# A change to a kernel

A Trainium2 kernel in raw Bass. Each change is traced through the code before it is run; then its result is given, and at the end why.

## The inputs

From the reference program:

~~~python
kernel_name = 'mk_sandwich_d1_jaxref_r8_1c7572'
~~~

The reference program's inputs, by name, type and shape:

~~~text
L0_attn_hidden_states: float32 [2, 1024, 128]
L0_attn_W_basis: float32 [64, 128]
L0_attn_W_v: float32 [128, 128]
L0_attn_b_v: float32 [128]
L0_attn_W_o: float32 [128, 128]
L0_attn_b_o: float32 [128]
L0_ffn_gate_w: float32 [64, 128]
L0_ffn_gate_bias: float32 [64]
L0_ffn_Wg: float32 [64, 88, 128]
L0_ffn_Wu: float32 [64, 88, 128]
L0_ffn_Wd: float32 [64, 128, 88]
L0_ffn_Sg: float32 [176, 128]
L0_ffn_Su: float32 [176, 128]
L0_ffn_Sd: float32 [128, 176]
~~~

## The kernel

This version passes the check below. Parts that the changes do not touch are left out, as marked.

~~~python
from contextlib import ExitStack
import numpy as np
import concourse.bass as bass
from concourse import mybir
F32 = mybir.dt.float32
F32R = mybir.dt.float32r
BF16 = mybir.dt.bfloat16
I32 = mybir.dt.int32
U32 = mybir.dt.uint32
ACT = mybir.ActivationFunctionType
ALU = mybir.AluOpType
AX = mybir.AxisListType
P = 128
# ... lines 14 to 21 left out
PACK = 8
PER_CHUNK = P // PACK
def build(nc, x, w_basis_t, w_v, b_v, w_o_t, b_o, gate_w_t, gate_bias, w_experts, w_shared_up,
          w_shared_down, out):
    batches, seq, C = x.shape
    R = w_basis_t.shape[1]
    TILES = batches * seq // P
    QUADS = TILES // 4
    QPB = seq // 512
    TPB = seq // P
    ROUNDS, SETS = w_experts.shape[0], w_experts.shape[1]
    SHARED, _, TWO_S = w_shared_up.shape
    SROWS = TWO_S // 2
    REST = SHARED * SROWS - P
# ... lines 36 to 38 left out
    E = EXPERTS
    GE = E // GROUPS
    assert C == P and QPB == 2 and SETS * PER_CHUNK == E and QUADS == 4
    SPARSE = (0, 1)
    DENSE = (2, 3)
    ST = 4 * len(SPARSE)
    CHOSEN = TOP_GROUPS * GE // 4
    HID = ROUNDS * PACK
    UNIT_TILES = 2
    PAIR_TILES = (ST * P * CHOSEN + E * (P - 1)) // P
    BURST = -(-PAIR_TILES // UNIT_TILES)
# ... lines 50 to 55 stand in the diff
    out_tiles = out.rearrange("b (t p) c -> p (b t) c", p=P)
    pair_x = nc.dram_tensor("pair_x", [PAIR_TILES * P, C], F32, kind="Internal").ap()
    pair_y = nc.dram_tensor("pair_y", [PAIR_TILES * P, C], F32, kind="Internal").ap()
    with ExitStack() as ctx:
# ... lines 60 to 66 left out
        ps = ctx.enter_context(nc.psum_tensor("ps", [P, 8, 512], F32))
        ident = sb("ident", [P, P])
        center = sb("center", [P, P])
        x_sb = sb("x_sb", [P, TILES, C])
# ... lines 71 to 122 left out
        vals = sb_early("vals", [P, TILES, C + 4])
# ... lines 124 to 158 left out
        marks = sb_early("marks", [P, ST, E], BF16)
        before = sb_early("before", [P, P], BF16)
        ones = sb_early("ones", [P, P], BF16)
        tile_before = sb_early("tile_before", [E, E], BF16)
        through = sb_early("through", [E, E], BF16)
        factor = sb_early("factor", [E, 2], BF16)
        tile_no = sb_early("tile_no", [E, P])
        tile_start = sb_early("tile_start", [E, ST])
        over = sb_early("over", [E, ST])
        tiles_of = sb_early("tiles_of", [E, 1], BF16)
        passed = sb_early("passed", [E, P], BF16)
# ... lines 170 to 184 left out
        s_x = [sem(f"x_loaded{q}") for q in range(QUADS)]
# ... lines 186 to 205 left out
        s_llo = sem("lat_lo_ready")
# ... lines 207 to 227 left out
        s_sc = sem("scores_ready")
# ... lines 229 to 237 left out
        s_rt = sem("route_t_ready")
# ... lines 239 to 261 left out
        s_out = sem("out_stored")
# ... lines 263 to 267 left out
        s_tiles = sem("tiles_counted")
        s_rank = sem("ranks_psum")
        s_slots = sem("slots_ready")
        s_place = sem("places_ready")
        s_end = sem("tile_ends_psum")
        s_pass = sem("passed_ready")
        s_unit = sem("unit_table_psum")
        s_tab = sem("unit_table_ready")
        s_ysh = sem("shared_y_kept")
# ... lines 277 to 299 left out
        def stage(name):
            if name[0] in "ACNT" and len(name) == 3:
                return name[0], int(name[1]), int(name[2])
            return name[0], int(name[1:]), 0
# ... lines 304 to 352 stand in the diff
        NORMS = [("S", 0)] + [st[:2] for st in POOL_ORDER if st[0] in "SDX"]
        VARIANCES = [st[:2] for st in DVE_ORDER if st[0] in "SX"]
# ... lines 355 to 361 stand in the diff
        def buffer_of(what, q):
            return q % 2 + (0 if what == "S" else 2)
        FIRST = [(q, c, False) for q in range(QUADS) for c in range(SHARED)]
        FIRST += [(q, c, True) for q in DENSE for c in range(SETS)]
# ... lines 366 to 380 left out
        PER_ROUND = len(DENSE) * SETS
        ALL_STEPS = STEPS0 + ROUNDS * PER_ROUND
        LAG = 2
        DEEP = 4
        WD = 2 * P
        def gate_bank(k):
            return 4 if k % 2 == 0 else 2
        LAST_S = ALL_STEPS - PER_ROUND
        LAST = [(q, c, 0, 512 if q == DENSE[0] else 256)
                for pair in ((0, 1), (2, 3)) for q in DENSE for c in pair]
        LAST += [(DENSE[1], c, 256, 256) for c in range(SETS)]
        UNITS = [(q, 0, 4) for q in DENSE[:-1]] + [(DENSE[-1], lo, 2) for lo in (0, 2)]
# ... lines 393 to 400 left out
        ACT_TAIL = stages(
            "Z0 Z1 R3 K7 Z2 Z3 Z4 Z5 Z6 Z7 O0 Z8 Z9 O1 Z10 Z11 P0 Y1 Y2 "
        )
        DVE_TAIL = stages(
            "W6 Z0 Z1 V6 R3 Z2 K7 Z3 V7 Z4 C0 Z5 Z6 Z7 Z8 S0 Z9 N0 Z10 Z11 O2 N1 N2 "
        )
        POOL_TAIL = stages("Y0 ")
# ... lines 408 to 411 left out
        def step_of(r, k):
            return r * PER_ROUND + STEPS0 + k
# ... lines 414 to 428 left out
                engine.wait_ge(s_wlo, n + 1 - SETS)
        def x_parts(q):
            if q in SPARSE:
                return xs_hi, xs_lo, 512 * q
            return x_hi, x_lo, 512 * dense_at(q)
        ROUND_STEPS = [(r, k) for r in range(1, ROUNDS - 1) for k in range(PER_ROUND)]
        WEIGH_AT = {(BURST_AFTER + 1) * PER_ROUND + 7 + 5 * t: t for t in range(ST - 1)}
        HALVE_AT = {at + 1: t for at, t in WEIGH_AT.items()}
        SUM_AT = {at + 2: t for at, t in WEIGH_AT.items()}
        MOMENTS_AT = {at + 3: t for at, t in WEIGH_AT.items()}
        FINISH_AT = {at + 5: t for at, t in WEIGH_AT.items()}
        block = ctx.enter_context(nc.Block())
        @block.sync
        def _(sp):
            for n in range(2):
                sp.dma_start(x_sb[:, n, :], x_tiles[:, n, :]).then_inc(s_x0[n], 16)
            for half in range(2):
# ... lines 446 to 452 stand in the diff
            load_quad(2)
            load_quad(3)
            own = P - SROWS
            ups = [w_shared_up[c].rearrange("h (g n) -> h g n", g=2) for c in range(SHARED)]
            full = sh_raw[:, 0, 0:WD].rearrange("p (g n) -> p g n", g=2)
            sp.dma_start(full[:, :, 0:SROWS], ups[0]).then_inc(s_shl, 16)
            sp.dma_start(full[:, :, SROWS:P], ups[1][:, :, 0:own]).then_inc(s_shl, 16)
            sp.dma_start(sh_raw[0:SROWS, 0, WD:WD + P], w_shared_down[0]).then_inc(s_shl, 16)
            sp.dma_start(sh_raw[SROWS:P, 0, WD:WD + P],
                         w_shared_down[1, 0:own]).then_inc(s_shl, 16)
            sp.dma_start(sh_raw[:, 1, 0:REST], ups[1][:, 1, own:SROWS]).then_inc(s_shl, 16)
            sp.dma_start(sh_raw[:, 1, GATE_AT:GATE_AT + REST],
                         ups[1][:, 0, own:SROWS]).then_inc(s_shl, 16)
            sp.dma_start(sh_raw[0:REST, 1, WD:WD + P],
                         w_shared_down[1, own:SROWS]).then_inc(s_shl, 16)
            for n in range(2 * SETS):
                sp.dma_start(w_raw[:, n, :], w_experts[n // SETS, n % SETS]).then_inc(s_wl[n], 16)
            sp.wait_ge(s_zero, 1)
            for n in range(PAIR_TILES // 8):
                sp.dma_start(pair_x[8 * P * n:8 * P * n + 8 * P].rearrange("(p a) c -> p (a c)", a=8),
                             zero[:]).then_inc(s_fill, 16)
            def late_weights():
# ... lines 475 to 478 left out
                for k in range(PACK):
                    for c in range(0, SETS, 2):
                        e = PER_CHUNK * c
                        rows = w_experts[:, c:c + 2, :, WD:WD + P].rearrange(
# ... lines 483 to 486 left out
            def load_late(n):
                for _ in range(min(n, len(late))):
                    done = LATE - len(late)
                    if done >= 3:
                        sp.wait_ge(s_late[done % 3], 16 * (done // 3))
                    to, src = late.pop(0)
                    sp.dma_start(to, src).then_inc(s_late[done % 3], 16)
            def load_pairs(g):
                if g >= 4:
                    sp.wait_ge(s_pxp, 2 * (g - 4) + 2)
# ... lines 497 to 499 left out
            def reload(n):
                old = n - 2 * SETS
                sp.wait_ge(s_whi, old + 1)
                wait_w_lo(sp, old)
                sp.wait_ge(s_down, last_user(old) + 1)
                sp.dma_start(w_raw[:, n % (2 * SETS), :], w_experts[n // SETS, n % SETS]
                             ).then_inc(s_wl[n % (2 * SETS)], 16)
            BEFORE = (BURST_AFTER + 3) * SETS
            for n in range(2 * SETS, BEFORE):
                if n == BEFORE - 3:
                    load_late(len(late))
                    for k in range(CHOSEN):
                        sp.wait_ge(s_scat[k], 16 * ST)
# ... lines 513 to 515 left out
                if n == 2 * SETS:
                    sp.wait_ge(s_fill, 16 * (PAIR_TILES // 8))
                    sp.wait_ge(s_rw, SETS * len(DENSE))
                    sp.wait_ge(s_tab, 1)
                    sp.wait_ge(s_ysh, 2)
                    sp.wait_ge(s_slots, ST)
                load_late(3)
            load_pairs(4)
            for u in range(BURST):
                g = (u + 9) // 2
                if u % 2 == 1 and g < PAIR_TILES // 4:
                    load_pairs(g)
                sp.wait_ge(s_po, u + 1)
                sp.dma_start(pair_y[2 * P * u:2 * P * u + 2 * P].rearrange("(t p) c -> p t c", p=P),
                             pair_out[:, u % 4]).then_inc(s_ps[u % 4], 16)
            for n in range(BEFORE, ROUNDS * SETS):
# ... lines 532 to 543 stand in the diff
            g = nc.gpsimd
            steps = [0]
            def link(ins):
                steps[0] += 1
                ins.then_inc(s_pool, 1)
                pool.wait_ge(s_pool, steps[0])
# ... lines 550 to 555 left out
            link(g.memset(vals[:, :, C:C + 4], (EPS * C) ** 0.5))
            g.affine_select(out=ident[:], in_=ident[:], compare_op=ALU.not_equal, fill=1.0, base=0,
                            pattern=[[-1, P]], channel_multiplier=1)
            link(g.affine_select(out=mask_f[:], in_=mask_f[:], compare_op=ALU.is_ge,
                            fill=MASKED, base=0, pattern=[[-1, P]], channel_multiplier=1))
# ... lines 561 to 563 left out
            def make_select():
                link(g.memset(sel_f[:], 0.0))
                for base in (0, -E):
                    link(g.affine_select(out=sel_f[:], in_=sel_f[:], compare_op=ALU.not_equal,
                                         fill=ROUTED_SCALE, base=base, channel_multiplier=1,
# ... lines 569 to 571 left out
            def make_rank_constants():
# ... lines 573 to 579 left out
                for c in range(1, SETS):
                    link(g.affine_select(out=factor[:, 0:1], in_=factor[:, 0:1],
                                         compare_op=ALU.not_equal, fill=float(PACK + P),
                                         base=1 - PER_CHUNK * c, pattern=[[0, 1]],
# ... lines 584 to 588 left out
                g.affine_select(out=through[:], in_=through[:], compare_op=ALU.is_ge, fill=0.0,
                                base=0, pattern=[[1, E]], channel_multiplier=-1)
                g.affine_select(out=factor[:], in_=factor[:], compare_op=ALU.is_gt, fill=0.0,
                                base=E - 1, pattern=[[0, 2]], channel_multiplier=-1)
# ... lines 593 to 596 left out
            def scatter(n):
                t, half = n // 4, n % 4
                if n == 0:
                    pool.wait_ge(s_fill, 16 * (PAIR_TILES // 8))
                    pool.wait_ge(s_xn2, len(SPARSE))
                if half == 0:
                    pool.wait_ge(s_slots, t + 1)
# ... lines 604 to 619 left out
            def inv_sqrt_sparse(t):
                pool.wait_ge(s_fvar, t + 1)
                own = slice(t % 2, t % 2 + 1)
# ... lines 623 to 625 left out
            def low_part(q):
                pool.wait_ge(s_x2, q + 1)
                pool.wait_ge(s_xhi, q + 1)
                hi, lo, at = x_parts(q)
# ... lines 630 to 735 left out
        def _(act):
# ... lines 737 to 743 left out
            def keep_latent(q):
                own = slice(512 * q, 512 * q + 512)
                act.wait_ge(s_lat, q + 1)
                a.copy(lat_hi[:, own], ps[:, 1, :]).then_inc(s_lhi, 1)
                act.wait_ge(s_lhi, q + 1)
                a.activation(lat_hl[0:R, own], lat_hi[0:R, own], ACT.Identity,
# ... lines 750 to 756 left out
            def norm_x1(q):
                if q >= 1:
                    act.wait_ge(s_x2p, q)
                scale(NORMS.index(("X", q)), 2 + q % 2, lambda t: x1_sb[:, 4 * q + t, :],
# ... lines 761 to 769 left out
                                 accum_out=att_var[:, q % 2, 2 * h + t:2 * h + t + 1])
                a.copy(att[:, q % 2, 2 * h:2 * h + 2, :], bank[:, :, 0:C]).then_inc(s_att, 1)
            def exp_rows_of(q, r):
                k = 4 * q + r
# ... lines 774 to 781 stand in the diff
            def keep_turn(q, n):
                act.wait_ge(s_etp, TURNS.index((q, n)) + 1)
                src, dst = turn_of(q, n)
                if 4 * q + n // 2 >= 2:
# ... lines 786 to 795 left out
            def keep_logits(q):
# ... lines 797 to 799 left out
                a.activation(scores[:, q % 2].rearrange("p t e -> p (t e)"), ps[:, 1, 0:4 * E],
                             ACT.Tanh, scale=0.5).then_inc(s_sc, 1)
# ... lines 802 to 820 left out
            def gate(k, s, w=512):
# ... lines 822 to 851 left out
            for n in range(2, 4):
                a.dma_start(x_sb[:, n, :], x_tiles[:, n, :]).then_inc(s_x0[n], 16)
# ... lines 854 to 858 left out
            a.dma_start(bo_sb[:], b_o.to_broadcast([P, C])).then_inc(s_bol, 16)
# ... lines 860 to 863 left out
            for what, q, n in ACT_ORDER:
# ... lines 865 to 897 left out
                elif what == "O":
                    act.wait_ge(s_down, SHARED * q + SHARED)
                    a.copy(y_t[:, q, :], ps[:, acc_bank(q), :]).then_inc(s_ysh, 1)
# ... lines 901 to 958 left out
        def _(dve):
            v = nc.vector
            steps = [0]
            def link(ins):
                steps[0] += 1
                ins.then_inc(s_dve, 1)
                dve.wait_ge(s_dve, steps[0])
            def statistics(k, src, loaded=None, n=4):
# ... lines 967 to 973 left out
                link(ins)
# ... lines 975 to 978 left out
            def flat(t3):
                return t3.rearrange("p a b -> p (a b)")
            def latent_lo(q):
                own = slice(512 * q, 512 * q + 512)
                dve.wait_ge(s_lhi, q + 1)
                link(v.tensor_tensor(lat_lo[:, own], ps[:, 1, :], lat_hi[:, own], ALU.subtract))
                v.tensor_scalar(lat_hl[R:2 * R, own], lat_lo[R:2 * R, own], SCALE, None,
# ... lines 986 to 993 stand in the diff
                                AX.X, ALU.max, negate=True).then_inc(s_max, 1)
            def norm_x0():
                dve.wait_ge(s_dev0, 1)
                v.reciprocal(rstd[:, 0], first_dev[:, 0:4]).then_inc(s_rstd, 1)
                dve.wait_ge(s_rstd, 1)
                for t in range(4):
                    ins = v.tensor_scalar(xn[:, 0, t, :], x_sb[:, t, :], mv[:, 0, t, 0:1],
                                          rstd[:, 0, t:t + 1], ALU.subtract, ALU.mult)
                    ins.then_inc(s_xn0, 1)
            def add_attention(q):
                k = 2 + q % 2
                dve.wait_ge(s_rstd, NORMS.index(("D", q)) + 1)
                for t in range(4):
                    ins = v.scalar_tensor_tensor(
                        out=x1_sb[:, 4 * q + t, :], in0=att[:, q % 2, t, 0:C],
                        scalar=rstd[:, k, t:t + 1], in1=x_sb[:, 4 * q + t, :],
# ... lines 1010 to 1012 left out
            def route_lo(q):
                dve.wait_ge(s_rthi, dense_at(q) + 1)
                low = route_t[E:P, :]
                tt(low, ps[E:P, 1, :], low, ALU.subtract).then_inc(s_rt, 1)
            def sigmoid_of_tanh(q):
                dve.wait_ge(s_sc, q + 1)
                own = scores[:, q % 2]
                v.tensor_scalar(own, own, 0.5, 0.5, ALU.mult, ALU.add).then_inc(s_sig, 1)
# ... lines 1021 to 1063 left out
            def center_rows(n):
                dve.wait_ge((s_wvl, s_bol)[n], (16 * 3, 16)[n])
                rows = (wo_sb, bo_sb)[n]
                link(v.bn_stats(wo_stats[:, n, :], rows[:]))
                link(v.bn_aggr(wo_mean[:, n, :], wo_stats[:, n, :]))
                v.tensor_scalar(rows[:], rows[:], wo_mean[:, n, 0:1], None,
                                ALU.subtract).then_inc((s_woc, s_boc)[n], 1)
            def keep_values(q):
                dve.wait_ge(s_vp, q + 1)
                dve.wait_ge(s_bias, 1)
                v.tensor_tensor(vals[:, 4 * q:4 * q + 4, 0:C],
                                ps[:, 7, :].rearrange("p (t c) -> p t c", t=4),
                                bo_sb[:, :].unsqueeze(1).to_broadcast([P, 4, C]),
                                ALU.add).then_inc(s_v, 1)
            def weigh(k, s, q, group, lo=0, w=512):
# ... lines 1079 to 1081 left out
                v.tensor_tensor(up_w[:, k % 2, 0:w], ps[:, gate_bank(k) + 1, 0:w],
                                route_w[:, group, 512 * dense_at(q) + lo:512 * dense_at(q) + lo + w],
# ... lines 1084 to 1090 left out
                                ALU.mult).then_inc(s_hid, 1)
            def mark(q):
                v.tensor_scalar(marks[:, 4 * q:4 * q + 4, :], left[:, :, 0:E], TAKEN, None,
                                ALU.is_equal).then_inc(s_mark, 1)
# ... lines 1095 to 1107 stand in the diff
                    ins = v.max(chosen[:, t, :], place[:, t, :])
                link(ins)
# ... lines 1110 to 1120 stand in the diff
                v.tensor_copy(unit_at[:, 0:2, 1, :], down[:, 0:2, :])
                v.tensor_copy(unit_at[:, 2:, 1, :], down).then_inc(s_tab, 1)
            def pair_weights(i):
                t = i // 3
                if i == 0:
                    dve.wait_ge(s_route, len(SPARSE))
                if i % 3 == 0:
                    link(tt(found[:], place[:, t, :].unsqueeze(1).to_broadcast([P, CHOSEN, E]),
                            chosen[:, t, :].unsqueeze(2).to_broadcast([P, CHOSEN, E]), ALU.is_equal))
                elif i % 3 == 1:
                    link(tt(found[:], found[:],
                            weights[:, t, :].unsqueeze(1).to_broadcast([P, CHOSEN, E]), ALU.mult))
                else:
                    link(v.tensor_reduce(pair_w[:, t, :], found[:], AX.X, ALU.add))
                if i + 1 == 3 * ST:
# ... lines 1136 to 1143 left out
            def pair_hidden(u):
# ... lines 1145 to 1147 left out
                bank = ps[:, 2 + u % 2, :].rearrange("p (t n) -> p t n", t=UNIT_TILES)
# ... lines 1149 to 1169 left out
            def sum_pairs(t):
                b, own = t % 3, t % 2
# ... lines 1172 to 1175 left out
                tt(total[:, own, :], picked[:, b, 0], picked[:, b, 1], ALU.add).then_inc(s_red, 1)
            def moments(t):
                own = t % 2
# ... lines 1179 to 1183 left out
                v.bn_aggr(f_mv[:, own, :], f_stats[:, own, :]).then_inc(s_fvar, 1)
            def finish(t):
                own = t % 2
# ... lines 1187 to 1189 left out
                tt(x_sb[:, t, :], total[:, own, :], x1_sb[:, t, :], ALU.add).then_inc(s_fy, 1)
            for what, q, n in DVE_ORDER:
                if what == "S":
                    if q:
                        dve.wait_ge(s_x[q], 16)
# ... lines 1195 to 1240 left out
                elif what == "Z":
                    rows = REST if is_rest(q) else P
# ... lines 1243 to 1272 left out
            for what, k, _ in DVE_TAIL:
                if what == "Z":
                    q, c, lo, w = LAST[k]
# ... lines 1276 to 1287 left out
                elif what == "C":
                    load = (ROUNDS * SETS - 1) % (2 * SETS)
                    dve.wait_ge(s_wl[load], 16 * len(range(load, ROUNDS * SETS, 2 * SETS)))
                    rows = w_raw[:, load, WD:WD + P]
# ... lines 1292 to 1306 left out
                elif what == "N":
                    q, first, n = UNITS[k]
# ... lines 1309 to 1314 left out
                    for t in range(n):
                        tile = 4 * q + first + t
                        ins = v.scalar_tensor_tensor(
# ... lines 1318 to 1323 left out
        def _(pe):
            t_ = nc.tensor
            def bank_free(at, kinds, last):
                st = stage_before(at, kinds)
                if st:
                    pe.wait_ge(last[st[0]], (dense_at(st[1]) if st[0] == "G" else st[1]) + 1)
            def bank0_free(at):
                found = [st for st in PE_ORDER[:at]
                         if st[0] in "PE" or (st[0] == "T" and turn_bank(*st[1:]) == 0)]
# ... lines 1333 to 1340 left out
            def wait_turn(q, n):
                pe.wait_ge(s_eta, TURNS.index((q, n)) + 1)
            def turn_xn(q, at):
# ... lines 1344 to 1346 left out
                for t in range(4):
                    if q == 0:
                        pe.wait_ge(s_xn0, t + 1)
                    mm = t_.transpose(ps[:, 0, P * t:P * t + P], xn[:, q % 2, t, :], ident[:])
                mm.then_inc(s_xn_tp, 1)
            def bank7_free(at):
                st = stage_before(at, "VC")
                if st:
                    what, q, r = st
                    if what == "C":
                        pe.wait_ge(s_att, 2 * q + r // 2 + 1)
# ... lines 1358 to 1364 stand in the diff
                return users[-1] if users else None
            def banks23_free(at):
                st = banks23_user(at)
                if st and st[0] == "Z":
                    pe.wait_ge(s_hid, st[1] + 1)
                elif st and st[0] == "A":
                    pe.wait_ge(s_exp, 4 * st[1] + st[2] + 1)
                elif st:
                    pe.wait_ge(s_rw, SETS * dense_at(st[1]) + 2 * st[2] + 2)
            def latent(q, at):
# ... lines 1375 to 1377 left out
                bank1_free(at)
                t_.matmul(ps[:, 1, :], wb_sb[:], xn_t[:, q % 2, :], start=True,
                          stop=True).then_inc(s_lat, 1)
            def values(q, at):
                pe.wait_ge(s_xn_t, q + 1)
                pe.wait_ge(s_wvo, 1)
                bank7_free(at)
                for t in range(4):
                    mm = t_.matmul(ps[:, 7, P * t:P * t + P], xn_t[:, q % 2, P * t:P * t + P],
# ... lines 1387 to 1393 stand in the diff
                    banks23_free(at)
                if rows_before(q, r):
                    pe.wait_ge(s_exp, rows_before(q, r))
                pe.wait_ge(s_lhs, q + 1)
                pe.wait_ge(s_llo, q + 1)
                first = rows_bank(q, r)
# ... lines 1400 to 1406 stand in the diff
                mm = t_.matmul(o[:, w - P:w], ident_r[:], mask_rows[:], start=False, stop=True,
                               skip_group_check=True)
                mm.then_inc(s_rows, 1)
            def turn_exp(q, n, at):
                k = 4 * q + n // 2
                m = TURNS.index((q, n))
                pe.wait_ge(s_exp, k + 1)
                if turn_bank(q, n) == 0:
                    bank0_free(at)
                elif m == 0:
                    pe.wait_ge(s_bias, 1)
# ... lines 1418 to 1424 stand in the diff
                mm.then_inc(s_etp, 1)
            def weigh_values(q, r, at):
                pe.wait_ge(s_v, q + 1)
                k = 4 * q + r
                pe.wait_ge(s_eta, turns_through(k))
                if r % 2 == 0:
                    bank7_free(at)
                i = keys_of(q) - 4 + r
# ... lines 1433 to 1439 stand in the diff
                bank0_free(at)
                pe.wait_ge(s_xn2, q + 1)
                for t in range(4):
                    mm = t_.transpose(ps[:, 0, P * t:P * t + P], normed(q, t), ident[:])
                mm.then_inc(s_x2p, 1)
            def logits(q, at):
                bank1_free(at)
# ... lines 1447 to 1449 left out
                for t in range(4):
                    mm = t_.matmul(ps[:, 1, E * t:E * t + E], x2_t[:, P * t:P * t + P], gw_sb[:],
                                   start=True, stop=True)
                mm.then_inc(s_lg, 1)
            def turn_route(q, at):
                bank1_free(at)
                pe.wait_ge(s_route, q + 1)
                for t in range(4):
                    mm = t_.transpose(ps[:, 1, P * t:P * t + P],
                                      route[:, t, :, :].rearrange("p d e -> p (d e)"), ident[:])
                mm.then_inc(s_rtp, 1)
            def spread_route(q, h, at):
                pe.wait_ge(s_const, 2)
                pe.wait_ge(s_rt, dense_at(q) + 1)
# ... lines 1464 to 1494 left out
            def down(s, q, weights_, n, start=False, stop=False, lo=0, w=512):
# ... lines 1496 to 1498 left out
            def last_down(s):
                pe.wait_ge(s_wc, 1)
                pe.wait_ge(s_hid, s + 1)
                for t in range(2):
                    own = slice(P * t, P * t + P)
                    mm = t_.matmul(ps[:, unit_bank(len(UNITS) - 1), own], hid[:, s % DEEP, own], wc[:],
                                   start=False, stop=True, skip_group_check=True)
                mm.then_inc(s_yp, 1)
# ... lines 1507 to 1525 left out
            def first_down(s):
                q, c, routed = FIRST[s]
                starts = not routed and c == 0
                if starts:
# ... lines 1530 to 1536 left out
                    else:
                        pe.wait_ge(s_ysh, 2)
                raw = w_raw[:, c, :] if routed else sh_raw[:, c, :]
                down(s, q, raw, REST if is_rest(s) else P, start=starts,
                     stop=q in SPARSE and c + 1 == SHARED)
# ... lines 1542 to 1571 stand in the diff
                if q == 0:
                    pe.wait_ge(s_tab, 1)
                else:
                    pe.wait_ge(s_ysht, q)
                pe.wait_ge(s_ysh, q + 1)
                for t in range(4):
                    mm = t_.transpose(ps[:, 6, P * t:P * t + P], y_t[:, q, P * t:P * t + P], ident[:])
                mm.then_inc(s_yshp, 1)
            pe.wait_ge(s_const, 1)
            def keep_busy(n):
                for _ in range(n):
                    t_.matmul(ps[:, 6, 0:P], ident[:], ident[:], start=True, stop=True)
            keep_busy(8)
            for at, (what, q, n) in enumerate(PE_ORDER):
# ... lines 1586 to 1589 left out
                elif what == "Q":
                    latent(q, at)
                elif what == "K":
                    pe.wait_ge(s_woc, 1)
                    t_.matmul(ps[:, 7, 0:C], wv_sb[:], wo_sb[:], start=True,
                              stop=True).then_inc(s_wvop, 1)
                    t_.matmul(ps[:, 6, 0:C], bv_sb[:, 0:1].to_broadcast([P, P]), wo_sb[:],
# ... lines 1597 to 1607 left out
                elif what == "G":
# ... lines 1609 to 1611 left out
                elif what == "F":
                    logits(q, at)
                elif what == "Z":
                    first_gate_up(q, at)
# ... lines 1616 to 1621 stand in the diff
                if u % 2 == 0:
                    pe.wait_ge(s_pin[g % 4], 16 * (g // 4 + 1))
                if u >= 1:
                    pe.wait_ge(s_px, u)
                for t in range(UNIT_TILES):
                    mm = t_.transpose(ps[:, 4, P * t:P * t + P],
                                      pair_in[:, g % 4, 2 * (u % 2) + t, :], ident[:])
                mm.then_inc(s_pxp, 1)
            def unit_offsets(i):
                _, at = nc.values_load_multi_w_load_instructions(
                    unit_at[0:1, i].rearrange("p a t -> p (a t)"), engines=[mybir.EngineType.PE],
                    min_val=0, max_val=C * (E - 1),
                    skip_runtime_bounds_check_because="63 rows of 0 or 1, times 8, 128 or 136")
                return at[0:UNIT_TILES], at[UNIT_TILES:]
            def pair_gate_up(u, at):
# ... lines 1637 to 1639 left out
                for t in range(UNIT_TILES):
                    first = nc.s_assert_within(
                        at[t], min_val=0, max_val=WD * (SETS - 1) + PACK * (PER_CHUNK - 1),
                        skip_runtime_bounds_check_because="63 rows of 0 or 1, times 8 or 136")
                    own = gu_w[:, :, bass.ds(first, WD)].rearrange("p r (h n) -> p h r n", h=2)
                    mm = t_.matmul(ps[:, 2 + u % 2, 256 * t:256 * t + 2 * HID],
                                   pair_xt[:, u % 2, P * t:P * t + P],
                                   own[:, :, :, 0:PACK],
                                   start=True, stop=True)
                mm.then_inc(s_pgu, 1)
            def turn_pair_hidden(u):
# ... lines 1651 to 1653 left out
                for t in range(UNIT_TILES):
                    mm = t_.transpose(ps[0:HID, 5, P * t:P * t + P],
                                      pair_h[:, u % 2, t, :], ident[:])
                mm.then_inc(s_php, 1)
            def pair_down(u, at):
# ... lines 1659 to 1663 left out
                rows = down_w[:, :, :].rearrange("k e h -> k (e h)")
                for t in range(UNIT_TILES):
                    mm = t_.matmul(ps[:, pair_bank(u), P * t:P * t + P],
                                   pair_ht[:, u % 2, P * t:P * t + P], rows[:, bass.ds(at[t], C)],
                                   start=True, stop=True)
                mm.then_inc(s_pdn, 1)
# ... lines 1670 to 1675 left out
            def burst(lagged):
# ... lines 1677 to 1683 left out
                pe.wait_ge(s_tab, 1)
# ... lines 1685 to 1710 left out
            for what, k, _ in PE_TAIL:
                if what == "Z":
                    q, c, lo, w = LAST[k]
# ... lines 1714 to 1716 left out
                elif what == "D":
# ... lines 1718 to 1722 left out
                    else:
                        q, c, lo, w = LAST[kd]
# ... lines 1725 to 1728 left out
                elif what == "T":
# ... lines 1730 to 1732 left out
                    q, first, n = UNITS[k]
                    for t in range(n):
                        mm = t_.matmul(ps[:, unit_bank(k), P * t:P * t + P],
# ... lines 1736 to 1738 left out
                    if k + 1 < len(UNITS):
                        mm.then_inc(s_yp, 1)
def kernel(L0_attn_hidden_states, L0_attn_W_basis, L0_attn_W_v, L0_attn_b_v, L0_attn_W_o,
# ... lines 1742 to 1745 left out
    E, I, H = L0_ffn_Wg.shape
# ... lines 1747 to 1749 left out
    down = (np.asarray(L0_ffn_Wd).reshape(sets, PER_CHUNK, H, rounds, PACK)
# ... lines 1751 to 1774 left out
~~~

## The check

Each version is built for the chip and then run in the instruction-level simulator with its race detector on. The run must end, and the outputs must be finite and agree with the reference within bounds. A version can fail by a data race, a semaphore race, a deadlock, NaN or inf, wrong values, a read of memory that it has not written, or a refusal by the build. The simulator fills memory that was never written with NaN and refuses most reads of bytes that still belong to an earlier tile.

## Change 1, to the kernel above

~~~diff
--- before.py
+++ after.py
@@ -50,6 +50,10 @@
     PAIR_TILES = BURST * UNIT_TILES
     BURST_AFTER = 4
     assert CHOSEN == 8 and PAIR_TILES <= P
+    def stored(t):
+        return 4 * (0, 2, 1, 3)[t // 4] + t % 4
+    def rows_of(tiles, first, n):
+        return tiles[:, stored(first):stored(first) + n, :]
     def dense_at(q):
         return q - DENSE[0]
     x_tiles = x.rearrange("b (t p) c -> p (b t) c", p=P)
@@ -304,49 +308,49 @@
         def stages(names):
             return [stage(name) for name in names.split()]
         PE_ORDER = stages(
-            "P0 Q0 K0 A00 V0 P1 A01 A02 T00 Q1 A03 T02 C00 C01 T04 T06 A10 C02 C03 A11 P2 T10 "
-            "V1 A12 A13 T11 Q2 T12 T13 C10 C11 P3 T14 A20 V2 Q3 T15 T16 A21 T17 C12 C13 T20 "
-            "A22 A23 E0 V3 F0 T22 A30 C20 T24 A31 T26 C21 T30 A32 T31 C22 C23 T32 T33 C30 A33 "
-            "E1 T34 F1 T35 C31 T36 Z0 T37 C32 C33 Z1 D0 E2 F2 D1 Z2 X0 E3 F3 Z3 X1 D2 G2 Z4 X2 D3 "
-            "Z5 D4 Z6 N20 X3 D5 N21 Z7 Z8 D6 G3 Z9 D7 Z10 D8 N30 D9 N31 Z11 Z12 D10 Z13 D11 "
-            "Z14 D12 Z15 D13 "
+            "P0 Q0 K0 P1 A00 V0 A01 A02 T00 Q1 A03 T02 C00 C01 T04 P2 T06 A10 V1 C02 C03 Q2 A11 "
+            "T10 A12 A13 A20 A21 T12 T14 P3 V2 A22 C10 A23 T16 T20 Q3 T21 T22 C11 T23 C12 C13 "
+            "C20 T24 C21 E0 T25 V3 T26 F0 T27 A30 C22 C23 A31 T30 A32 T31 E1 F1 X0 X1 X2 X3 T32 "
+            "T33 C30 A33 T34 T35 C31 T36 Z0 T37 C32 C33 E2 Z1 D0 F2 D1 Z2 E3 F3 Z3 D2 G2 Z4 D3 "
+            "Z5 D4 Z6 N20 D5 N21 Z7 Z8 D6 G3 Z9 D7 Z10 D8 N30 D9 N31 Z11 Z12 D10 Z13 D11 Z14 D12 "
+            "Z15 D13 "
         )
         ACT_ORDER = stages(
-            "P0 Q0 K0 A00 P1 A01 T00 Q1 T02 A02 A03 C01 T04 T06 A10 R0 C03 A11 T10 P2 T11 A12 "
-            "T12 T13 Q2 C11 P3 A13 T14 T15 Q3 T16 T17 Y0 A20 A21 C13 R1 E0 T20 A22 R2 F0 A23 "
-            "L0 L1 T22 T24 A30 T26 C21 A31 T30 C23 T31 Y1 T32 T33 A32 E1 T34 F1 T35 A33 C31 Z0 "
-            "T36 T37 Y2 C33 Z1 E2 F2 Y3 O0 Z2 E3 F3 Z3 R3 G2 Z4 O1 Z5 Z6 N20 N21 Z7 Z8 G3 Z9 "
-            "Z10 N30 N31 Z11 Z12 Z13 R4 Z14 R5 Z15 R6 "
+            "P0 Q0 K0 A00 P1 A01 T00 T02 Q1 A02 A03 C01 T04 P2 T06 R0 Q2 C03 A10 A11 A12 T10 A13 "
+            "A20 P3 T12 A21 T14 A22 Q3 T16 T20 T21 T22 Y0 C11 T23 C13 A23 T24 R1 T25 C21 E0 T26 "
+            "T27 R2 F0 L0 C23 L1 A30 A31 T30 Y1 T31 E1 T32 F1 T33 A32 T34 T35 A33 Y2 C31 Z0 T36 "
+            "T37 E2 C33 F2 Z1 Y3 O0 Z2 E3 F3 Z3 R3 G2 Z4 O1 Z5 Z6 N20 N21 Z7 Z8 G3 Z9 Z10 N30 "
+            "N31 Z11 Z12 Z13 R4 Z14 R5 Z15 R6 "
         )
         DVE_ORDER = stages(
-            "S0 P0 S1 B0 B1 Q0 K0 A00 V0 A01 A02 S2 A03 Q1 A10 S3 A11 A12 V1 A13 U0 Q2 A20 X0 "
-            "V2 A21 Q3 A22 A23 U1 V3 X1 A30 F0 A31 H0 A32 J0 I0 L0 O0 U2 M0 A33 X2 F1 H1 J1 Z0 "
-            "I1 L1 O1 Z1 U3 X3 M1 F2 H2 Y0 Z2 J2 F3 I2 O2 M2 Y1 Z3 G2 H3 J3 Z4 Y2 Z5 I3 O3 "
-            "M3 Y3 Z6 Z7 Z8 G3 Z9 Z10 Z11 Z12 Z13 R4 Z14 R5 Z15 R6 "
+            "S0 S1 P0 B0 B1 Q0 K0 A00 Q1 V0 A01 A02 S2 A03 V1 A10 A11 A12 A13 S3 U0 Q2 A20 X0 "
+            "A21 A22 V2 Q3 A23 U1 V3 X1 A30 F0 A31 H0 A32 U2 J0 I0 L0 X2 O0 M0 F1 A33 H1 J1 Z0 "
+            "I1 L1 O1 M1 Y0 Y1 Y2 Y3 Z1 F2 U3 H2 X3 J2 I2 O2 Z2 F3 M2 Z3 G2 H3 J3 Z4 Z5 I3 O3 M3 "
+            "Z6 Z7 Z8 G3 Z9 Z10 Z11 Z12 Z13 R4 Z14 R5 Z15 R6 "
         )
         POOL_ORDER = stages(
-            "B0 S1 P1 S2 P2 S3 D0 K0 P3 X0 R0 D1 R1 R2 F0 X1 L0 L1 E0 J0 D2 M0 F1 X2 J1 E1 D3 "
-            "X3 F2 M1 E2 J2 R3 F3 M2 E3 I0 J3 I1 M3 "
+            "S1 P1 B0 S2 S3 P2 D0 K0 P3 X0 R0 R1 R2 F0 D1 D2 L0 X1 L1 E0 X2 J0 M0 F1 E1 J1 F2 D3 "
+            "X3 J2 M1 E2 R3 M2 F3 E3 I0 J3 I1 M3 "
             + " ".join(f"I{n}" for n in range(2, 32))
         )
         ROWS = [(q, r) for q in range(QUADS) for r in range(4)]
-        TURNS = [(q, 2 * r + h) for q, r in ROWS for h in range(1 + (4 * (q % QPB) + r) // 4)]
+        TURNS = [(q, 2 * r + h) for q, r in ROWS for h in range(1 + (4 * (q // QPB) + r) // 4)]
         def turns_through(row):
             return sum(4 * q + n // 2 <= row for q, n in TURNS)
         def normed(q, t):
             return x2_rows[:, 4 * q + t, :] if q in SPARSE else xn2[:, t, :]
         def rows_bank(q, r):
-            if q % QPB == 0:
+            if q // QPB == 0:
                 return 2 + r
             return 2 + 2 * (r % 2)
         def rows_before(q, r):
             mine = rows_bank(q, r)
-            own = range(mine, mine + 1 + q % QPB)
+            own = range(mine, mine + 1 + q // QPB)
             found = [k for k, (p, n) in enumerate(ROWS[:4 * q + r])
-                     if rows_bank(p, n) in own or rows_bank(p, n) + p % QPB in own]
+                     if rows_bank(p, n) in own or rows_bank(p, n) + p // QPB in own]
             return found[-1] + 1 if found else 0
         def keys_of(q):
-            return 4 * (q % QPB) + 4
+            return 4 * (q // QPB) + 4
         def stage_before(at, kinds):
             found = [st for st in PE_ORDER[:at] if st[0] in kinds]
             return found[-1] if found else None
@@ -355,7 +359,7 @@
         def turn_bank(q, n):
             return 6 if TURNS.index((q, n)) % 2 == 0 else 0
         def turn_of(q, n):
-            tiles = min(4, 4 * (q % QPB) + n // 2 + 1 - 4 * (n % 2))
+            tiles = min(4, 4 * (q // QPB) + n // 2 + 1 - 4 * (n % 2))
             first = 4 * (n % 2)
             return (ps[:, turn_bank(q, n), 0:P * tiles],
                     exp_t[:, n // 2 % 2, first:first + tiles, :].rearrange("p j n -> p (j n)"))
@@ -446,7 +450,7 @@
                 sp.dma_start(wb_sb[:, R * half:R * half + R], w_basis_t).then_inc(s_wb, 16)
             def load_quad(q):
                 sp.dma_start(x_sb[:, 4 * q:4 * q + 4, :],
-                             x_tiles[:, 4 * q:4 * q + 4, :]).then_inc(s_x[q], 16)
+                             rows_of(x_tiles, 4 * q, 4)).then_inc(s_x[q], 16)
             load_quad(1)
             sp.dma_start(gw_sb[:], gate_w_t).then_inc(s_gwl, 16)
             sp.dma_start(gb_sb[:], gate_bias.to_broadcast([P, E])).then_inc(s_gwl, 16)
@@ -532,12 +536,12 @@
                 reload(n)
             for t in range(ST):
                 sp.wait_ge(s_fy, t + 1)
-                sp.dma_start(out_tiles[:, t, :], x_sb[:, t, :]).then_inc(s_out, 16)
+                sp.dma_start(out_tiles[:, stored(t), :], x_sb[:, t, :]).then_inc(s_out, 16)
             for u, (q, first, n) in enumerate(UNITS):
                 for t in range(4 * q + first, 4 * q + first + n, n if u + 1 < len(UNITS) else 1):
                     tiles = slice(t, t + (n if u + 1 < len(UNITS) else 1))
                     sp.wait_ge(s_y, u + 1 + t - (4 * q + first))
-                    sp.dma_start(out_tiles[:, tiles, :], x_sb[:, tiles, :]).then_inc(s_out, 16)
+                    sp.dma_start(rows_of(out_tiles, t, tiles.stop - t), x_sb[:, tiles, :]).then_inc(s_out, 16)
             sp.wait_ge(s_out, 16 * (ST + len(UNITS) + UNITS[-1][2] - 1))
         @block.gpsimd
         def _(pool):
@@ -774,8 +778,8 @@
                 act.wait_ge(s_max, k + 1)
                 if k >= 2:
                     act.wait_ge(s_etp, turns_through(k - 2))
-                width = P * (4 * (q % QPB) + r + 1)
-                rows = ps[:, rows_bank(q, r):rows_bank(q, r) + 1 + q % QPB, :]
+                width = P * (4 * (q // QPB) + r + 1)
+                rows = ps[:, rows_bank(q, r):rows_bank(q, r) + 1 + q // QPB, :]
                 a.activation(exp_rows[:, r % 2, 0:width],
                              rows.rearrange("p a b -> p (a b)")[:, 0:width], ACT.Exp,
                              bias=neg_max[:, k:k + 1]).then_inc(s_exp, 1)
@@ -986,8 +990,8 @@
                                 ALU.mult).then_inc(s_llo, 1)
             def row_max(q, r):
                 k = 4 * q + r
-                width = P * (4 * (q % QPB) + r + 1)
-                rows = ps[:, rows_bank(q, r):rows_bank(q, r) + 1 + q % QPB, :]
+                width = P * (4 * (q // QPB) + r + 1)
+                rows = ps[:, rows_bank(q, r):rows_bank(q, r) + 1 + q // QPB, :]
                 dve.wait_ge(s_rows, k + 1)
                 v.tensor_reduce(neg_max[:, k:k + 1],
                                 rows.rearrange("p a b -> p (a b)")[:, 0:width],
@@ -1095,13 +1099,13 @@
             def count_tiles():
                 dve.wait_ge(s_cnt, 1)
                 dve.wait_ge(s_tri, 1)
-                link(v.tensor_scalar(over[:], tile_start[:], ps[0:E, 6, 0:1], None, ALU.is_lt))
+                link(v.tensor_scalar(over[:], tile_start[:], ps[0:E, 1, 0:1], None, ALU.is_lt))
                 link(v.tensor_reduce(over[:, 0:1], over[:], AX.X, ALU.add))
                 v.tensor_copy(tiles_of[:], over[:, 0:1]).then_inc(s_tiles, 1)
             def give_slots():
                 dve.wait_ge(s_rank, 1)
                 link(v.scalar_tensor_tensor(out=place[:].rearrange("p t e -> p (t e)"),
-                                            in0=ps[:, 6, :], scalar=1.0,
+                                            in0=ps[:, 1, :], scalar=1.0,
                                             in1=marks[:].rearrange("p t e -> p (t e)"),
                                             op0=ALU.add, op1=ALU.mult))
                 for t in range(ST):
@@ -1110,11 +1114,11 @@
                 v.tensor_scalar(slots[:], chosen[:], -1.0, None, ALU.add).then_inc(s_slots, ST)
             def find_passed():
                 dve.wait_ge(s_end, 1)
-                v.tensor_scalar(passed[:], tile_no[:], ps[0:E, 6, 0:1], None,
+                v.tensor_scalar(passed[:], tile_no[:], ps[0:E, 1, 0:1], None,
                                 ALU.is_ge).then_inc(s_pass, 1)
             def keep_units():
                 dve.wait_ge(s_unit, 1)
-                gate, down = [ps[0:1, 6, P * i:P * i + PAIR_TILES].rearrange("p (u t) -> p u t", t=UNIT_TILES)
+                gate, down = [ps[0:1, 1, P * i:P * i + PAIR_TILES].rearrange("p (u t) -> p u t", t=UNIT_TILES)
                               for i in (1, 2)]
                 v.tensor_copy(unit_at[:, 0:BURST, 0, :], gate)
                 v.tensor_copy(unit_at[:, BURST:, 0, :], gate[:, 0:2, :])
@@ -1358,7 +1362,11 @@
                     else:
                         pe.wait_ge(s_v, q + 1)
             def bank1_free(at):
-                bank_free(at, "QFG", {"Q": s_llo, "F": s_sc, "G": s_rt})
+                st = stage_before(at, "QFGX")
+                if st and st[0] == "X":
+                    pe.wait_ge(*(((s_tiles, 1), (s_slots, ST), (s_pass, 1), (s_tab, 1))[st[1]]))
+                else:
+                    bank_free(at, "QFG", {"Q": s_llo, "F": s_sc, "G": s_rt})
             def banks23_user(at):
                 users = [st for st in PE_ORDER[:at]
                          if st[0] in "AN" or (st[0] == "Z" and st[1] % 2 == 1)]
@@ -1387,7 +1395,6 @@
                                    wvo_sb[:], start=True, stop=True)
                 mm.then_inc(s_vp, 1)
             def score_rows(q, r, at):
-                base = (q // QPB) * seq
                 i = keys_of(q) - 4 + r
                 st = banks23_user(at)
                 if st and st[0] == "N":
@@ -1400,7 +1407,8 @@
                 own = lat_hl[:, 512 * q + P * r:512 * q + P * r + P]
                 for lo in range(0, P * i + P, 512):
                     w = min(512, P * i + P - lo)
-                    keys = slice(base + lo, base + lo + w)
+                    own_keys = 512 * (q % QPB + QPB * (lo // 512))
+                    keys = slice(own_keys, own_keys + w)
                     o = ps[:, first + lo // 512, :]
                     t_.matmul(o[:, 0:w], own, lat_hi[:, keys], start=True, stop=False)
                     mm = t_.matmul(o[:, 0:w], own, lat_lo[:, keys], start=False, stop=True)
@@ -1418,7 +1426,7 @@
                 else:
                     wait_turn(*TURNS[m - 2])
                 first = 4 * (n % 2)
-                tiles = range(first, min(first + 4, k % (4 * QPB) + 1))
+                tiles = range(first, min(first + 4, 4 * (q // QPB) + n // 2 + 1))
                 for j in tiles:
                     mm = t_.transpose(ps[:, turn_bank(q, n), P * (j - first):P * (j - first) + P],
                                       exp_rows[:, k % 2, P * j:P * j + P], ident[:])
@@ -1433,7 +1441,7 @@
                 for j in range(i + 1):
                     mm = t_.matmul(ps[:, 7, 256 * (r % 2):256 * (r % 2) + C + 1],
                                    exp_t[:, r % 2, j, :],
-                                   vals[:, (q // QPB) * TPB + j, 0:C + 1], start=(j == 0),
+                                   vals[:, 4 * (q % QPB + QPB * (j // 4)) + j % 4, 0:C + 1], start=(j == 0),
                                    stop=(j == i))
                 mm.then_inc(s_pv, 1)
             def expert_input(q, at):
@@ -1542,30 +1550,29 @@
             def count_choices():
                 pe.wait_ge(s_mark, len(SPARSE))
                 pe.wait_ge(s_tri, 1)
-                pe.wait_ge(s_ysh, 1)
                 for t in range(ST):
-                    mm = t_.matmul(ps[0:E, 6, 0:1], marks[:, t, :], ones[:, 0:1], start=t == 0,
+                    mm = t_.matmul(ps[0:E, 1, 0:1], marks[:, t, :], ones[:, 0:1], start=t == 0,
                                    stop=t + 1 == ST)
                 mm.then_inc(s_cnt, 1)
             def rank_choices():
                 pe.wait_ge(s_tiles, 1)
                 flat = marks[:].rearrange("p t e -> p (t e)")
-                t_.matmul(ps[:, 6, :], before[:], flat, start=True, stop=False)
-                t_.matmul(ps[:, 6, :], tiles_of[:, 0:1].to_broadcast([E, P]),
+                t_.matmul(ps[:, 1, :], before[:], flat, start=True, stop=False)
+                t_.matmul(ps[:, 1, :], tiles_of[:, 0:1].to_broadcast([E, P]),
                           tile_before[:, :].unsqueeze(1).to_broadcast([E, ST, E]),
                           start=False, stop=True)
                 for d in range(1, ST):
-                    mm = t_.matmul(ps[:, 6, E * d:E * ST], ones[:], flat[:, 0:E * (ST - d)],
+                    mm = t_.matmul(ps[:, 1, E * d:E * ST], ones[:], flat[:, 0:E * (ST - d)],
                                    start=False, stop=True, skip_group_check=True)
                 mm.then_inc(s_rank, 1)
             def tile_ends():
                 pe.wait_ge(s_slots, ST)
-                t_.matmul(ps[0:E, 6, 0:1], through[:], tiles_of[:], start=True,
+                t_.matmul(ps[0:E, 1, 0:1], through[:], tiles_of[:], start=True,
                           stop=True).then_inc(s_end, 1)
             def tabulate_units():
                 pe.wait_ge(s_pass, 1)
                 for i in range(2):
-                    mm = t_.matmul(ps[0:1, 6, P * i + P:P * i + 2 * P], factor[:, i:i + 1], passed[:],
+                    mm = t_.matmul(ps[0:1, 1, P * i + P:P * i + 2 * P], factor[:, i:i + 1], passed[:],
                                    start=True, stop=True)
                 mm.then_inc(s_unit, 1)
             def turn_shared(q):
@@ -1616,6 +1623,7 @@
                 elif what == "D":
                     first_down(q)
                 elif what == "X":
+                    bank1_free(at)
                     (count_choices, rank_choices, tile_ends, tabulate_units)[q]()
             def turn_pairs(u):
                 g = u // 2
~~~

### Trace

1. Inventory, in diff order.
 - New `stored` and `rows_of` permute quads 0,1,2,3 to DRAM quads 0,2,1,3.
 - All four stage orders are rewritten. On PE, `X0 X1 X2 X3` moves up to just after `F1`, ahead of `T32`.
 - `TURNS`, `rows_bank`, `rows_before`, `keys_of` and `turn_of` take `q // QPB` in place of `q % QPB`.
 - `load_quad` and the output stores go through the permutation.
 - The exp and row-max widths change in the same way (banks 2 to 5).
 - The DVE readers of the routing tables move from bank 6 to bank 1.
 - `bank1_free` gains an X case on s_tiles, s_slots, s_pass and s_tab.
 - `score_rows` slices keys by `own_keys`; `turn_exp` gets a new tile range; `weigh_values` gets a new `vals` index.
 - The X matmuls write bank 1, and `pe.wait_ge(s_ysh, 1)` goes.
 - The X dispatch calls `bank1_free(at)`.

2. Permutation. QPB=2, QUADS=4, TILES=16. stored(4)=8, stored(8)=4, stored(12)=12. Internal quad 1 is thus batch 1's first half, and quad 2 is batch 0's second half. In general the batch is q%2 and the half is q//2. The loads at n=0..3 use x_tiles[:, n] with stored(n)=n, so they agree. The sparse stores use stored(t) for t=0..7. The dense stores call rows_of with t=8 and n=4, giving DRAM tiles 4:8; then t=12 and t=13 as (12,2) or single tiles. No range crosses a quad, so all of them land correctly.

3. Causal keys. For q=2, r=1: i=keys_of(2)-4+1=5, so the width is 768. lo=0 gives own_keys=0 and w=512. lo=512 gives own_keys=1024 and w=256, which is quad 2. For q=3 the starts are 512 and 1536. For q=1 only 512 appears, w from 128 to 512. These are the right batches. The latents needed are at most quad q, covered by `s_llo, q + 1`. The value index for q=3, j=5 is 4*(1+2)+1=13, in quad 3; `s_v, q + 1` covers it. Values are consistent.

4. Turns. (q, n) gives one turn per row for q=0,1 and two for q=2,3, in all 4+4+8+8=24. The PE order reads T00 T02 T04 T06 T10 T12 T14 T16 T20..T27 T30..T37, the same sequence as TURNS. The banks alternate 6,0. For T27, first=4 and tiles is range(4, 8); turn_of gives min(4, 4+3+1-4)=4. They match.

5. Score banks. Quads 0,1 use one bank, 2+r. Quads 2,3 use pairs (2,3) and (4,5). For A20, own is 2,3 and the last overlap is row (1,1), k=5, so the wait is s_exp≥6. For A21, own is 4,5 and the last is (1,3), so the wait is s_exp≥8. Exp waits for s_max, so row-max has read too. These accesses are ordered. Z0 in banks 4,5 follows T36, which waited for s_exp≥16.

6. Bank 7. V1 follows C01 and precedes C02; V3 follows C21 and precedes C22. bank7_free for V3 gives s_att≥2*2+0+1=5, and for C22 it gives s_v≥4. Both close on the printed lines.

7. Bank 1. X0's predecessor is F1, so the wait is s_sc≥2. X1 waits for s_tiles, X2 for s_slots≥8, X3 for s_pass, and F2, whose predecessor is X3, for s_tab. Reader and writer never overlap, and with the tables out of bank 6 the dropped s_ysh wait has nothing left to protect there as far as the printed users show. acc_bank is left out.

8. Does PE's earlier X0 get its marks? `count_choices` begins with `pe.wait_ge(s_mark, len(SPARSE))`, that is s_mark≥2. `mark(q)` increments s_mark once for each q, so the mark for quad 1 is required. It needs `left`, computed for quad 1 on DVE. The DVE dispatch is partly left out, but the order around it is printed: `F1 A33 H1 J1 Z0 I1 L1 O1 M1 Y0 Y1 Y2 Y3`. Only F1, whose natural reading is the sigmoid of quad 1's scores, comes before A33. The routing stages H1 to M1 and the four table stages Y0 to Y3 all come after it.

9. What does DVE's A33 need? `row_max(3, 3)` has k=15 and executes `dve.wait_ge(s_rows, k + 1)`, so s_rows≥16. The sixteenth increment is `mm.then_inc(s_rows, 1)` in score_rows(3, 3), PE stage A33. In the new PE order: `A32 T31 E1 F1 X0 X1 X2 X3 T32 T33 C30 A33`. PE's A33 is behind X0. Each engine runs one in-order stream, so a wait that is not met holds all behind it.

10. Follow the values. PE has issued 15 score stages (A32 included), so s_rows tops out at 15. PE stops at X0 with s_mark=1. DVE passes A32 and runs J0 to M0, which gives the first mark, then F1, then stops at A33 waiting for s_rows≥16. The second mark is beyond that wait. PE waits for DVE and DVE for PE.

11. Could the hidden dispatch put the mark before A33? Even then X1 waits for `s_tiles, 1` from `count_tiles`, the first of four DVE functions matching Y0 to Y3, again after A33. A second cycle stands as well: DVE's Z0 precedes I1 to M1, and PE's Z0 stands after X3 and T36. The old order had A33 and Z0 to Z2 ahead of X0 on PE, so neither cycle existed there.

12. Can ACT or Pool break the cycle? ACT's A33 needs s_max≥16 from the same blocked DVE stage, and neither engine increments s_rows or s_mark in the printed code. Nothing else supplies the two counts.

13. Weighing. The index remapping and the move to bank 1 hold up. The cycle PE X0 → s_mark → DVE behind A33 → s_rows → PE A33 behind X0 is fixed by program order and occurs on every schedule. The forecast is a hang in which PE stops at the count of choices and DVE at row-max (3,3), before any output is compared.

Verdict before the run: it deadlocks (chance of passing: 4 in 100).

### Result

The version deadlocked.

~~~text
DeadlockException: Deadlock detected!
simulate(): machine quiescent with 14 timeline(s) still parked — deadlock:
  Core 0: DVE waits for ACT, ACT waits for DVE.
  Core 0: DVE is stuck at I-2555 (TensorTensor, kernel.py:988): lat_hi_ready (Sem126) is 1 and must be >= 2. ACT I-1263 (TensorCopy, kernel.py:751) would add 1, but comes 3 instructions after I-1257, where ACT is stuck; 2 more instructions would add to it.
  Core 0: ACT is stuck at I-1257 (Activation, kernel.py:783): row_max_ready (Sem136) is 1 and must be >= 2. DVE I
~~~

## Trying a fix

DVE waits in `latent_lo(1)` for `lat_hi_ready` 2, supplied by ACT's Q1; ACT waits in A01's exp for `row_max_ready` 2, whose DVE line is cut. DVE lists Q1 before A01, ACT the reverse: the change moved both. More new orders are circular: step 10's X0 holds; PE A21 needs exp 8, ACT A13 needs T12 behind A21; ACT P3 precedes T12, whose bank 0 PE P3 needs; PE A23 needs exp 10, ACT A21 needs T16 behind A23. Pool S3 before P2 is likely another. The repair must give every wait an earlier producer. One swap cannot, so DVE and Pool return to their working orders; PE and ACT follow theirs, rewritten for one turn per row in quad 1 and two in quad 2. The permutation and bank 1 stay.

~~~diff
--- before.py
+++ after.py
@@ -309,27 +309,27 @@
             return [stage(name) for name in names.split()]
         PE_ORDER = stages(
-            "P0 Q0 K0 P1 A00 V0 A01 A02 T00 Q1 A03 T02 C00 C01 T04 P2 T06 A10 V1 C02 C03 Q2 A11 "
-            "T10 A12 A13 A20 A21 T12 T14 P3 V2 A22 C10 A23 T16 T20 Q3 T21 T22 C11 T23 C12 C13 "
-            "C20 T24 C21 E0 T25 V3 T26 F0 T27 A30 C22 C23 A31 T30 A32 T31 E1 F1 X0 X1 X2 X3 T32 "
-            "T33 C30 A33 T34 T35 C31 T36 Z0 T37 C32 C33 E2 Z1 D0 F2 D1 Z2 E3 F3 Z3 D2 G2 Z4 D3 "
-            "Z5 D4 Z6 N20 D5 N21 Z7 Z8 D6 G3 Z9 D7 Z10 D8 N30 D9 N31 Z11 Z12 D10 Z13 D11 Z14 D12 "
-            "Z15 D13 "
+            "P0 Q0 K0 A00 V0 P1 A01 A02 T00 Q1 A03 T02 C00 C01 T04 T06 A10 C02 C03 A11 P2 T10 "
+            "V1 A12 A13 T12 Q2 C10 C11 P3 T14 A20 V2 Q3 T16 A21 C12 C13 T20 T21 A22 A23 E0 V3 "
+            "F0 T22 T23 A30 C20 T24 T25 A31 T26 T27 C21 T30 A32 T31 C22 C23 T32 T33 C30 A33 "
+            "E1 T34 F1 T35 C31 T36 Z0 T37 C32 C33 Z1 D0 E2 F2 D1 Z2 X0 E3 F3 Z3 X1 D2 G2 Z4 X2 D3 "
+            "Z5 D4 Z6 N20 X3 D5 N21 Z7 Z8 D6 G3 Z9 D7 Z10 D8 N30 D9 N31 Z11 Z12 D10 Z13 D11 "
+            "Z14 D12 Z15 D13 "
         )
         ACT_ORDER = stages(
-            "P0 Q0 K0 A00 P1 A01 T00 T02 Q1 A02 A03 C01 T04 P2 T06 R0 Q2 C03 A10 A11 A12 T10 A13 "
-            "A20 P3 T12 A21 T14 A22 Q3 T16 T20 T21 T22 Y0 C11 T23 C13 A23 T24 R1 T25 C21 E0 T26 "
-            "T27 R2 F0 L0 C23 L1 A30 A31 T30 Y1 T31 E1 T32 F1 T33 A32 T34 T35 A33 Y2 C31 Z0 T36 "
-            "T37 E2 C33 F2 Z1 Y3 O0 Z2 E3 F3 Z3 R3 G2 Z4 O1 Z5 Z6 N20 N21 Z7 Z8 G3 Z9 Z10 N30 "
-            "N31 Z11 Z12 Z13 R4 Z14 R5 Z15 R6 "
+            "P0 Q0 K0 A00 P1 A01 T00 Q1 T02 A02 A03 C01 T04 T06 A10 R0 C03 A11 T10 P2 A12 "
+            "T12 Q2 C11 P3 A13 T14 Q3 T16 Y0 A20 A21 C13 R1 T20 T21 E0 A22 R2 F0 A23 "
+            "L0 L1 T22 T23 T24 T25 A30 T26 T27 C21 A31 T30 C23 T31 Y1 T32 T33 A32 E1 T34 F1 "
+            "T35 A33 C31 Z0 T36 T37 Y2 C33 Z1 E2 F2 Y3 O0 Z2 E3 F3 Z3 R3 G2 Z4 O1 Z5 Z6 N20 N21 "
+            "Z7 Z8 G3 Z9 Z10 N30 N31 Z11 Z12 Z13 R4 Z14 R5 Z15 R6 "
         )
         DVE_ORDER = stages(
-            "S0 S1 P0 B0 B1 Q0 K0 A00 Q1 V0 A01 A02 S2 A03 V1 A10 A11 A12 A13 S3 U0 Q2 A20 X0 "
-            "A21 A22 V2 Q3 A23 U1 V3 X1 A30 F0 A31 H0 A32 U2 J0 I0 L0 X2 O0 M0 F1 A33 H1 J1 Z0 "
-            "I1 L1 O1 M1 Y0 Y1 Y2 Y3 Z1 F2 U3 H2 X3 J2 I2 O2 Z2 F3 M2 Z3 G2 H3 J3 Z4 Z5 I3 O3 M3 "
-            "Z6 Z7 Z8 G3 Z9 Z10 Z11 Z12 Z13 R4 Z14 R5 Z15 R6 "
+            "S0 P0 S1 B0 B1 Q0 K0 A00 V0 A01 A02 S2 A03 Q1 A10 S3 A11 A12 V1 A13 U0 Q2 A20 X0 "
+            "V2 A21 Q3 A22 A23 U1 V3 X1 A30 F0 A31 H0 A32 J0 I0 L0 O0 U2 M0 A33 X2 F1 H1 J1 Z0 "
+            "I1 L1 O1 Z1 U3 X3 M1 F2 H2 Y0 Z2 J2 F3 I2 O2 M2 Y1 Z3 G2 H3 J3 Z4 Y2 Z5 I3 O3 "
+            "M3 Y3 Z6 Z7 Z8 G3 Z9 Z10 Z11 Z12 Z13 R4 Z14 R5 Z15 R6 "
         )
         POOL_ORDER = stages(
-            "S1 P1 B0 S2 S3 P2 D0 K0 P3 X0 R0 R1 R2 F0 D1 D2 L0 X1 L1 E0 X2 J0 M0 F1 E1 J1 F2 D3 "
-            "X3 J2 M1 E2 R3 M2 F3 E3 I0 J3 I1 M3 "
+            "B0 S1 P1 S2 P2 S3 D0 K0 P3 X0 R0 D1 R1 R2 F0 X1 L0 L1 E0 J0 D2 M0 F1 X2 J1 E1 D3 "
+            "X3 F2 M1 E2 J2 R3 F3 M2 E3 I0 J3 I1 M3 "
             + " ".join(f"I{n}" for n in range(2, 32))
         )
~~~

Walking the four orders, every exp, turn and bank wait has its producer earlier: T12 precedes A21, T16 precedes ACT's A21, and T21 is evacuated before E0. Bank 1 closes too, since Y0 precedes F3, Y1 precedes G2, G2 precedes Y2 and Y3 precedes G3. The risk is in left-out lines: a wait hidden in the dispatch or in `keep_turn`, or a hidden reader tied to batch order, could still hang, race or give wrong values. Chance of passing: 77 in 100.

The patched version passed the check.

The run bears out the merged orders as a whole: the cycle the message reports is gone, and no race or wrong value follows. It was not run on a chip. The patch cures the fault; the permutation and bank 1 stay. Of the two moves of Q1 only DVE's made the reported cycle: ACT listed A01 before Q1 in the first version too. The patch takes back the whole reordering of DVE and Pool, and it gives up the earlier table stages: X0 stands behind Z2 again. The further cycles come from reading; no run tested them singly, nor the Pool hunk, which rests on left-out dispatch.

## Why change 1 failed

The deciding rule comes from the code: a wait holds everything behind it on its engine, so the stage orders and the waits between engines must together form no cycle. Before the change DVE's `A00 V0 A01 A02 S2 A03 Q1` posted row maximum (0,1) before DVE waited for ACT's Q1, which ACT lists behind A01.

The Trainium skill's architecture page gives each engine its own instruction stream, synchronized only through semaphores, so a chip would hang on the same cycle (not run).

The trace in hindsight. The outcome was reached by a wrong cause: steps 8 to 11 chose the X0/A33 cycle, and DVE's Q1 against ACT's A01 was never compared.

Step 10, "DVE passes A32", is false: DVE stops at Q1, with one row maximum posted.

Step 10, "PE has issued 15 score stages (A32 included)" and "PE stops at X0 with s_mark=1", is false: PE gets no further than T02, whose `pe.wait_ge(s_exp, k + 1)` needs 2, and the exp that would give it is the one where ACT is stuck.

Step 13, "PE stops at the count of choices and DVE at row-max (3,3)", is false: DVE stops at `latent_lo(1)`, ACT at exp row (0,1).

Step 2, "t=12 and t=13 as (12,2) or single tiles", is false: the stores are (12,2), then 14 and 15 singly.

Steps 8 to 11 rest on left-out dispatch for the mark and table stages. Their cycles are likely but were not reached. The patched version has neither: PE's A33 and Z0 precede X0, and DVE's M1 and Y0 may therefore stand behind A33 and Z0.

To carry over. When per-engine stage lists are reordered, merge them from the first stage and check each wait against the producer's position on the other engine. Here that means DVE's Q1 and A01 against ACT's A01 and Q1, before looking at late stages.
